# A change to a kernel

A Trainium2 kernel in raw Bass. Each change is traced through the code before it is run; then its result is given, and at the end why.

## The inputs

From the reference program:

~~~python
kernel_name = 'mk_early_fusion_d1_tok_img1024_r4_aae693'
~~~

The reference program's inputs, by name, type and shape:

~~~text
x: float32 [64, 3, 96, 96]
txt: float32 [64, 77, 256]
L0_tok_W: float32 [256, 768]
L0_tok_b: float32 [256]
L0_tok_cls_token: float32 [1, 1, 256]
L0_tok_pos_enc: float32 [1, 37, 256]
L0_attn_W_in: float32 [256, 1024]
L0_attn_conv_w: float32 [512, 4]
L0_attn_conv_b: float32 [512]
L0_attn_W_x: float32 [512, 48]
L0_attn_W_dt: float32 [16, 512]
L0_attn_b_dt: float32 [512]
L0_attn_A_log: float32 [512, 16]
L0_attn_D: float32 [512]
L0_attn_W_out: float32 [512, 256]
L0_ffn_index_b: int32 [512]
L0_ffn_index_t: int32 [512]
L0_ffn_sw1: float32 [128, 256]
L0_ffn_sb1: float32 [128]
L0_ffn_sw2: float32 [128, 256]
L0_ffn_sb2: float32 [128]
L0_ffn_sw3: float32 [256, 128]
L0_ffn_sb3: float32 [256]
L0_ffn_s_ln_g: float32 [128]
L0_ffn_s_ln_b: float32 [128]
L0_ffn_sg_w: float32 [1, 256]
L0_ffn_sg_b: float32 [1]
L0_ffn_eg_w: float32 [8, 256]
L0_ffn_eg_b: float32 [8]
L0_ffn_exp_bias: float32 [8]
L0_ffn_ew1: float32 [8, 128, 256]
L0_ffn_eb1: float32 [8, 128]
L0_ffn_ew2: float32 [8, 128, 256]
L0_ffn_eb2: float32 [8, 128]
L0_ffn_ew3: float32 [8, 256, 128]
L0_ffn_eb3: float32 [8, 256]
L0_ffn_sel_ln_g: float32 [128]
L0_ffn_sel_ln_b: float32 [128]
~~~

## The kernel

This version passes the check below. Parts that the changes do not touch are left out, as marked.

~~~python
from contextlib import ExitStack
import concourse.bass as bass
from concourse import mybir
ALU = mybir.AluOpType
ACT = mybir.ActivationFunctionType
AX = mybir.AxisListType
F32 = mybir.dt.float32
I32 = mybir.dt.int32
P = 128
EPS = 1e-5
BIG = 1e30
A_TOP = -1e-26
ON_POOL = ((2, 5, 8, 10, 12, 14),)
def fusion_kernel(nc, x_patches, txt_t, tok_w, tok_b, cls_t, pos_t, w_in, conv_w, conv_b, w_x, w_dt, b_dt,
                  a_log, d_skip, w_out, index_b, index_t, sw1, sb1, sw2, sb2, sw3, sb3, s_ln_g, s_ln_b,
                  gate_w, sg_b, eg_b, exp_bias, ew1, eb1, ew2, eb2, ew3, eb3, sel_ln_g, sel_ln_b, out):
    GROUPS, _, FK, IMG2 = x_patches.shape
    SEQ = 2
    IMG = IMG2 // SEQ
    TXT = txt_t.shape[-1]
    T = 1 + IMG + TXT
    TOK = SEQ * T
    DM = out.shape[2]
    DC = DM // P
    DI = d_skip.shape[0] * d_skip.shape[1]
    CH = DI // P
    NQ = 4
    DQ = P // NQ
# ... lines 29 to 35 left out
    R = w_dt.shape[0]
    H = sw3.shape[0]
    BATCH = GROUPS * SEQ
    ROWS = BATCH * T
    XRING, SLOTS, HRING = 8, 2, 5
    LEAD = 4
    M = index_b.shape[0] * index_b.shape[1]
    MT = M // P
    E = gate_w.shape[2] - 1
# ... lines 45 to 58 left out
    with ExitStack() as whole:
        def sem(name):
            return whole.enter_context(nc.semaphore(name))
        def sb_in(stack, name, shape, dt=F32):
            return stack.enter_context(nc.sbuf_tensor(name, shape, dt))
        psum = whole.enter_context(nc.psum_tensor("psum", [P, 8, 512], F32))
# ... lines 65 to 75 left out
        with ExitStack() as ctx:
# ... lines 77 to 91 left out
            wout = sb("wout", [P, CH, DM])
# ... lines 93 to 101 left out
            ident = sb("ident", [P, P])
# ... lines 103 to 107 left out
            h0 = sb("h0", [P, HRING, DC, TOK])
# ... lines 109 to 120 left out
            cbc = sb("cbc", [P, 2, NI, TOK])
# ... lines 122 to 139 left out
            e3 = sb("e3", [P, E, DM])
            gw = sb("gw", [P, DC, 1 + E])
            gb = sb("gb", [P, 1 + E])
            xb = sb("xb", [P, E])
            selg = sb("selg", [P, 1])
            selb = sb("selb", [P, 1])
            selb_e = sb("selb_e", [P, E, E])
            prio = sb("prio", [P, E])
# ... lines 148 to 153 left out
            sc = sb("sc", [P, MT, 1 + E])
            biased = sb("biased", [P, MT, E])
            best = sb("best", [P, MT])
            hot = sb("hot", [P, MT, E])
            two = sb("two", [P, MT, 2])
            wts = sb("wts", [P, MT, 2])
# ... lines 160 to 168 left out
            eb3r, eb3x = eb3_rows[:, 0], eb3_rows[:, 1]
            in_delta = delta4[:].rearrange("p h j c t -> p (h j c t)")
            a2 = in_delta[:, 0:2 * E * H].rearrange("p (m e h) -> p m e h", m=2, e=E)
            hg = in_delta[:, 2 * E * H:2 * E * H + MT * DM].rearrange("p (m d) -> p m d", m=MT)
            hot_t = in_delta[0:E, 2 * E * H + MT * DM:2 * E * H + MT * DM + MT * P].rearrange("e (m t) -> e m t", m=MT)
            in_u = u4[:].rearrange("p h j c t -> p (h j c t)")
            at = in_u[:, 0:2 * E * H].rearrange("p (m e h) -> p m e h", m=2, e=E)
            xm = in_u[:, 2 * E * H:2 * E * H + MT * DM].rearrange("p (m d) -> p m d", m=MT)
            in_ring = xr[:].rearrange("p k j t -> p (k j t)")
            a1 = in_ring[:, 0:MT * E * H].rearrange("p (m e h) -> p m e h", m=MT, e=E)
            zt = in_ring[:, MT * E * H:(MT + 2) * E * H].rearrange("p (m e t) -> p m e t", m=2, e=E)
            res = in_ring[:, (MT + 2) * E * H:(MT + 2) * E * H + MT * DM].rearrange("p (m d) -> p m d", m=MT)
            og = bbc[:].rearrange("p a n t -> p (a n t)")[:, 0:MT * DM].rearrange("p (m d) -> p m d", m=MT)
            xmt = cbc[:].rearrange("p a n t -> p (a n t)")[:, 0:DC * MT * P].rearrange("p (k m t) -> p k m t", k=DC, m=MT)
            lnb_row = xr[:, 0, 3, 0:P]
            gw3 = xr[:, 1].rearrange("p j t -> p (j t)")[:, 0:DM]
            flat = psum[:].rearrange("p b t -> p (b t)")
            YB, AB, BB, CB = 4, 5, 6, 7
            def slot(k):
                lo = (k % SLOTS) * 1024
# ... lines 189 to 195 stand in the diff
                return h2[:, g % 2]
            def gate_of(g):
                return {GROUPS - 2: sq[:, 0], GROUPS - 1: xh[:, 0, 0]}.get(g, gate[:])
            def vv_of(g):
                return {GROUPS - 2: sq[:, 1], GROUPS - 1: xh[:, 0, 1]}.get(g, vv[:])
            def ffn_free(e, g):
                if g == GROUPS - 2:
                    e.wait_ge(var_mm, GROUPS)
# ... lines 204 to 210 stand in the diff
                return psum[:, ffn_bank(g), 0:TOK]
            def vvar_ps(g):
                return psum[:, ffn_bank(g), TOK:2 * TOK]
            def f3_ps(g):
                return psum[0:T, ffn_bank(g), 0:SEQ * DM].rearrange("p (s d) -> p s d", s=SEQ)
            dbl_ps = psum[0:2 * NS + R, BB, 0:TOK]
            x2t_ps = psum[:, BB, 0:DC * TOK].rearrange("p (c s t) -> p c s t", c=DC, s=SEQ)
            tok_ps = psum[:, CB, 0:DC * 2 * IMG2].rearrange("p (c h t) -> p c h t", c=DC, h=2)
            var_ps = psum[:, CB, 0:TOK]
            rstd_ps = psum[:, CB, TOK:2 * TOK]
            def x_bank(half):
                return pair((CB, BB)[half])
            def conv_bank(half):
                return pair((CB, BB)[half])
            def z_bank(half):
                return pair((AB, CB)[half])
# ... lines 227 to 240 left out
            gw_in = sem("gw_in")
            ew_in = sem("ew_in")
            eb_in = sem("eb_in")
            pool_c = sem("pool_c")
# ... lines 245 to 250 left out
            xmt_mm = sem("xmt_mm")
            xmt_ev = sem("xmt_ev")
            gate_mm = sem("gate_mm")
            gate_act = sem("gate_act")
            gate_step = sem("gate_step")
# ... lines 256 to 258 left out
            a_done = sem("a_done")
            at_done = sem("at_done")
            shared_done = sem("shared_done")
            ev_done = sem("ev_done")
            est_step = sem("est_step")
            zn_done = sem("zn_done")
            eb3_mm = sem("eb3_mm")
            eb3_done = sem("eb3_done")
# ... lines 267 to 273 left out
            GW = [(gw[:], gate_w), (gb[:, 0:1], sg_b.partition_broadcast(P)), (gb[:, 1:], eg_b.partition_broadcast(P)),
                  (xb[:], exp_bias.partition_broadcast(P)), (selg[:], sel_ln_g), (selb[:], sel_ln_b)]
            GW_IN = 16 * len(GW)
            EW = [(e1[:], ew1), (e2[:], ew2), (e3[:], ew3)]
            EW_IN = 16 * len(EW)
            EB = [(eb1b, eb1.partition_broadcast(P)), (eb2b, eb2.partition_broadcast(P)), (eb3r, eb3)]
            EB_IN = 16 * len(EB)
            GATE_STEPS = 17
# ... lines 282 to 297 left out
            sz_done = sem("sz_done")
# ... lines 299 to 319 left out
            y_done = sem("y_done")
            h2_mm = sem("h2_mm")
            h2_ev = sem("h2_ev")
# ... lines 323 to 328 left out
            x2t_ev = sem("x2t_ev")
# ... lines 330 to 335 left out
            v_done = sem("v_done")
# ... lines 337 to 343 left out
            o_done = sem("o_done")
# ... lines 345 to 364 left out
            def runs(g):
                return not isinstance(g, int) or 0 <= g < GROUPS
# ... lines 367 to 383 left out
            with nc.Block() as block:
# ... lines 385 to 516 left out
                def _(pe):
                    def project(p, bank, at):
                        for c in range(2):
                            for k in range(DC):
                                mm = pe.matmul(bank[:, c], win[:, k, at + c * P:at + (c + 1) * P], xh[:, p, k],
# ... lines 522 to 526 left out
                    def tokens(g, count):
                        pe.wait_ge(xp_in, 16 * (g + count))
                        bank_c(g)
                        for c in range(DC):
                            for k in range(FK):
                                mm = pe.matmul(tok_ps[:, c, g % 2:g % 2 + count].rearrange("p h t -> p (h t)"), tokw[:, k, c * P:(c + 1) * P],
# ... lines 533 to 535 left out
                    def center(g):
                        pe.wait_ge(img_done, g + 1)
                        pe.wait_ge(txt_in, 16 * SEQ * (g + 1))
                        for c in range(DC):
                            for k in range(DC):
                                mm = pe.matmul(pair(CB)[:, c], (cent_d if c == k else neg_mean)[:], h0[:, g % HRING, k],
                                               start=(k == 0), stop=(k == DC - 1))
                        mm.then_inc(cent_mm, 1)
                    def var(g):
                        pe.wait_ge(sq_done, g + 1)
                        for k in range(DC):
                            mm = pe.matmul(var_ps, mean_w[:], sq[:, k], start=(k == 0), stop=(k == DC - 1))
# ... lines 548 to 556 left out
                    def convolve(g, half):
                        pe.wait_ge(xi_ev, 2 * g + 1 + half)
                        for c in range(2):
                            at = 2 * half + c
                            for t in range(TAPS):
                                mm = pe.matmul(conv_bank(half)[:, c].rearrange("p (s t) -> p s t", s=SEQ), conv_d[:, at, t],
# ... lines 563 to 576 left out
                    def proj_bcdt(g, p):
# ... lines 578 to 580 left out
                        for c in range(CH):
                            mm = pe.matmul(dbl_ps, wx[:, c], xs[:, p, c], start=(c == 0), stop=(c == CH - 1))
                        mm.then_inc(dbl_mm, 1)
                    def proj_delta(g):
                        pe.wait_ge(dbl_ev, g + 1)
                        if runs(g - 4):
                            pe.wait_ge(o_done, g - 3)
                        else:
                            need(pe, sz_done, 2 * g - 1)
                        for half in range(2):
                            for c in range(2):
                                mm = pe.matmul(dt_bank(half)[:, c], wdt[32:33 + R, (2 * half + c) * P:(2 * half + c + 1) * P],
                                               dbl[32:33 + R, :], start=True, stop=True)
                            mm.then_inc(dt_mm, 1)
                    def reduce_states(i, k):
                        c, n = k // NI, k % NI
                        y_ps = pair(YB)[:, c % 2]
                        if k % (2 * NI) == 0:
                            need(pe, y_done, CH // 2 * i + c // 2)
# ... lines 600 to 602 left out
                        for j in range(J):
                            mm = pe.matmul(y_ps[j * DQ:(j + 1) * DQ], fold[:], xr[:, k % XRING, j],
                                           start=False, stop=(n == NI - 1))
                        mm.then_inc(red_mm, 1)
                    def out_proj(g):
# ... lines 608 to 624 stand in the diff
                        if runs(g + 3):
# ... lines 626 to 631 stand in the diff
                        mm.then_inc(x2t_mm, 1)
                    def ffn_in(g):
                        pe.wait_ge(x2t_ev, g + 1)
                        if g < GROUPS - 2:
                            pe.wait_ge(h2_ev, g + 2)
# ... lines 637 to 639 left out
                        for a in range(2):
                            for k in range(DC):
                                mm = pe.matmul(f12_ps(g)[:, a], w12[:, k, a * H:(a + 1) * H], x2t[:, k].rearrange("p s t -> p (s t)"),
                                               start=(k == 0), stop=(k == DC - 1))
                        mm.then_inc(f12_mm, 1)
                    def v_center(g):
# ... lines 646 to 653 stand in the diff
                        pe.matmul(vvar_ps(g), mean_w[:], vsq[:], start=True, stop=True).then_inc(vvar_mm, 1)
                    def ffn_out(g):
                        if not isinstance(g, int) or g == 0:
                            pe.wait_ge(bias_in, 16 * 2 * SEQ)
                        elif g == GROUPS - 1:
                            pe.wait_ge(bias_in, 16 * 3 * SEQ)
                        pe.wait_ge(vn_done, g + 1)
                        for s in range(SEQ):
                            pe.matmul(f3_ps(g)[:, s], plus[0:T + 1], h2_of(g)[0:T + 1, s], start=True, stop=False)
                            mm = pe.matmul(f3_ps(g)[:, s], vv_of(g)[:, s * T:(s + 1) * T], w3[:], start=False, stop=True)
                        mm.then_inc(f3_mm, 1)
# ... lines 665 to 673 stand in the diff
                        proj_delta(0)
                        tokens(1, 1)
                        center(1)
# ... lines 677 to 679 left out
                            proj_x(1, 1, half)
                        for half in range(2):
                            convolve(1, half)
# ... lines 683 to 689 stand in the diff
                        v_var(GROUPS - 3)
                        ffn_out(GROUPS - 3)
                    def body(i):
                        p = i % 2
                        if i == -1:
                            return before_first()
# ... lines 696 to 705 stand in the diff
                                tokens(i + 2, 1)
                            if k == 1 and runs(i + 1):
                                proj_bcdt(i + 1, 1 - p)
                            if k == 2 and runs(i + 2):
                                center(i + 2)
                            if k == 3 and runs(i - 3):
                                ffn_out(i - 3)
                            if k == 3 and runs(i + 1):
                                proj_delta(i + 1)
                            if k == 7 and runs(i - 1):
                                out_proj(i - 1)
# ... lines 717 to 755 left out
                    def fold_means():
                        pe.wait_ge(const_in, CONST_IN)
                        pe.wait_ge(const_dve, CONST_DVE)
                        for o in range(DC):
                            for k in range(DC):
                                pe.matmul(psum[:, 0, o * 2 * H:(o + 1) * 2 * H], (cent_d if o == k else neg_mean)[:], w12[:, k],
                                          start=(k == 0), stop=(k == DC - 1))
                        pe.matmul(psum[:, 1, 0:DM], cent_h[:], gw3, start=True, stop=True)
                        pe.matmul(psum[:, 1, DM:2 * DM], lnb_row, w3[:], start=True, stop=True).then_inc(const_pe, 1)
                    over_steps(pe, body, first)
                    ga, gz = GROUPS - 2, GROUPS - 1
                    def turn_rows(m):
                        pe.wait_ge(xm_done, m + 1)
                        if m >= 1:
                            pe.wait_ge(xmt_ev, m)
                        for k in range(DC):
                            mm = pe.transpose(psum[:, YB, k * P:(k + 1) * P], xm[:, m, k * P:(k + 1) * P], ident[:])
# ... lines 773 to 780 stand in the diff
                        mm.then_inc(gate_mm, 1)
                    def hidden(m, j):
                        if m >= 1:
                            pe.wait_ge(a_done, 2 * m - 1 + j)
                        elif j == 0:
# ... lines 786 to 792 stand in the diff
                                               (e1, e2)[j][:, k, half * 512:(half + 1) * 512],
                                               start=(k == 0), stop=(k == DC - 1))
                        mm.then_inc(h12_mm, 1)
                    def turn_hot():
                        pe.wait_ge(gate_step, GATE_STEPS)
                        for m in range(MT):
                            mm = pe.transpose(psum[0:E, CB, m * P:(m + 1) * P], hot[:, m], ident[:])
                        mm.then_inc(hot_mm, 1)
                    def turn_out(m):
# ... lines 802 to 804 left out
                        else:
                            pe.wait_ge(o_done, GROUPS)
                        for x in range(E):
                            mm = pe.transpose(psum[:, 4 + x // 4, (x % 4) * P:(x % 4 + 1) * P], a1[:, m, x], ident[:])
                        mm.then_inc(zt_mm, 1)
                    def expert_out(m):
# ... lines 811 to 814 left out
                        pe.matmul(psum[:, BB + m % 2, 0:DM], hot_t[:, m], eb3x, start=True, stop=False)
                        pe.wait_ge(zt_ev, m + 1)
                        for x in range(E):
                            mm = pe.matmul(psum[:, BB + m % 2, 0:DM], zt[:, m % 2, x], e3[:, x], start=False, stop=(x == E - 1))
                        mm.then_inc(e3_mm, 1)
                    pe.wait_ge(gw_in, GW_IN)
                    v_center(ga)
                    h2_turn(gz)
                    v_var(ga)
# ... lines 824 to 842 stand in the diff
                    hidden(3, 0)
                    hidden(3, 1)
# ... lines 845 to 849 left out
                def _(act):
                    def exps(i, p, k):
# ... lines 852 to 862 left out
                        for j in range(J):
                            ins = nc.scalar.activation(slot(k)[:, j * TOK:(j + 1) * TOK], delta4[:, c // 2, j, c % 2], ACT.Exp,
                                                       scale=a_neg[:, c, j, n:n + 1])
                        ins.then_inc(exp_done, 1)
# ... lines 867 to 882 left out
                    def x_silu(g, p, half):
                        act.wait_ge(conv_mm, 2 * g + 1 + half)
                        need(act, red_mm, UNITS * (g - 2) + (2 * half + 1) * NI + 1)
                        for c in range(2):
                            at = 2 * half + c
                            ins = nc.scalar.activation(xs[:, p, at], conv_bank(half)[:, c], ACT.Silu, bias=cb[:, at:at + 1])
                        ins.then_inc(xs_done, 1)
                    def z_silu(g, p, half):
                        act.wait_ge(z_mm, 2 * g + 1 + half)
                        need(act, y_done, CH // 2 * (g - 2) + half + 1)
                        nc.scalar.activation(sz[:, p, 2 * half:2 * half + 2], z_bank(half), ACT.Silu).then_inc(sz_done, 1)
                    def dbl_copy(g):
                        act.wait_ge(dbl_mm, g + 1)
                        need(act, bc_out, 16 * g)
                        nc.scalar.activation(dbl[0:2 * NS + R, :], dbl_ps, ACT.Copy).then_inc(dbl_ev, 1)
# ... lines 898 to 907 left out
                    def h2_copy(g):
                        act.wait_ge(h2_mm, g + 1)
                        need(act, h2_out, 16 * g)
                        if g < GROUPS - 1:
# ... lines 912 to 918 stand in the diff
                        act.wait_ge(lv2_done, g + 1)
                        nc.scalar.activation(rs2[0:T], lv2[0:T], ACT.Exp, scale=-0.5).then_inc(rs2_done, 1)
                    def h2_scale(g):
                        act.wait_ge(rs2_done, g + 1)
                        need(act, x2t_mm, g)
                        for s in range(SEQ):
                            ins = nc.scalar.activation(h2n[0:T, s], h2_of(g)[0:T, s], ACT.Copy, scale=rs2[0:T, s:s + 1])
                        ins.then_inc(h2n_done, 1)
                    def x2t_copy(g):
                        act.wait_ge(x2t_mm, g + 1)
                        nc.scalar.activation(x2t[:], x2t_ps, ACT.Copy).then_inc(x2t_ev, 1)
                    def ffn_sigmoid(g):
                        act.wait_ge(f12_mm, g + 1)
                        if g < GROUPS - 2:
                            need(act, v_done, g)
# ... lines 934 to 943 left out
                    def ln3_rstd(g):
                        act.wait_ge(vvar_mm, g + 1)
                        nc.scalar.activation(vsq[:], vvar_ps(g), ACT.Ln, bias=eps[:, 0:1], scale=DM / H).then_inc(lv3_done, 1)
                        act.wait_ge(lv3_done, g + 1)
                        nc.scalar.activation(vvar_ps(g), vsq[:], ACT.Exp, scale=-0.5).then_inc(rs3_done, 1)
                    def out_copy(g):
                        act.wait_ge(f3_mm, g + 1)
                        need(act, out_out, 16 * g)
                        nc.scalar.activation(ob[0:T], f3_ps(g), ACT.Copy).then_inc(o_done, 1)
# ... lines 953 to 1052 left out
                    def rows_copy(m):
                        act.wait_ge(xmt_mm, m + 1)
                        nc.scalar.activation(xmt[:, :, m], psum[:, YB, 0:DC * P].rearrange("p (k t) -> p k t", k=DC),
                                             ACT.Copy).then_inc(xmt_ev, 1)
                    def affine(m):
                        act.wait_ge(hot_rs, 4 * m + 4)
                        for x in range(E):
                            ins = nc.scalar.activation(a1[:, m, x], a1[:, m, x], ACT.Identity,
                                                       bias=ebs[:, m, x:x + 1], scale=ers[:, m, x:x + 1])
                        ins.then_inc(zn_done, 1)
                    def zt_copy(m):
                        act.wait_ge(zt_mm, m + 1)
                        if m >= 2:
                            act.wait_ge(e3_mm, m - 1)
                        nc.scalar.activation(zt[:, m % 2].rearrange("p (a e) t -> p a (e t)", a=2), psum[:, 4:6, :],
                                             ACT.Copy, scale=selg[:, 0:1]).then_inc(zt_ev, 1)
                    def gate_silu(m):
                        act.wait_ge(a_done, 2 * m + 1)
                        if m >= 2:
                            act.wait_ge(ev_done, m - 1)
                        nc.scalar.activation(at[:, m % 2], a1[:, m], ACT.Silu).then_inc(at_done, 1)
                    ga, gz = GROUPS - 2, GROUPS - 1
                    ln2_rstd(gz)
                    h2_scale(gz)
                    out_copy(GROUPS - 3)
                    v_square(ga)
                    x2t_copy(gz)
                    ln3_rstd(ga)
                    expert_rstd(0)
                    ffn_sigmoid(gz)
                    expert_rstd(1)
# ... lines 1084 to 1113 stand in the diff
                        v = UNITS * i + k
                        dve.wait_ge(exp_done, v + 1)
                        dve.wait_ge(dbu_done, v + 1)
                        x = xr[:, k % XRING].rearrange("p j t -> p (j t)")
                        nc.vector.tensor_tensor_scan(x if k in on_pool(i) else slot(k), slot(k), x, 0.0,
                                                     ALU.mult, ALU.add).then_inc(scan_done, 1)
                    def times_c(i, p, k):
# ... lines 1121 to 1125 left out
                        nc.vector.tensor_tensor(xr[:, k % XRING], slot(k).rearrange("p (j t) -> p j t", j=J),
                                                cbc[:, p, k % NI].unsqueeze(1).to_broadcast([P, J, TOK]),
                                                ALU.mult).then_inc(c_dve, 1)
                    def y_out(g, p, half):
                        dve.wait_ge(red_mm, UNITS * g + 2 * NI * (half + 1))
                        need(dve, h2_mm, g - 1)
                        nc.vector.tensor_tensor(y[:, p, 2 * half:2 * half + 2], pair(YB), sz[:, p, 2 * half:2 * half + 2],
                                                ALU.mult).then_inc(y_done, 1)
# ... lines 1134 to 1161 left out
                    def ln2_stats(g):
                        dve.wait_ge(h2_ev, g + 1)
                        for s in range(SEQ):
                            ins = nc.vector.bn_stats(st2[0:T, s], h2_of(g)[0:T, s])
# ... lines 1166 to 1169 left out
                    def ln2_moments(g):
                        for s in range(SEQ):
                            ins = nc.vector.bn_aggr(mv2[0:T, s], st2[0:T, s])
                        ins.then_inc(mv2_done, 1)
# ... lines 1174 to 1176 left out
                    def ffn_first(g):
                        dve.wait_ge(fs_done, g + 1)
                        nc.vector.scalar_tensor_tensor(out=gate_of(g), in0=f12_ps(g)[:, 0], scalar=b1[:, 0:1], in1=gate_of(g),
                                                       op0=ALU.add, op1=ALU.mult).then_inc(gate_done, 1)
                    def ffn_second(g):
# ... lines 1182 to 1186 left out
                        nc.vector.scalar_tensor_tensor(out=vv_of(g), in0=f12_ps(g)[:, 1], scalar=b2[:, 0:1], in1=gate_of(g),
                                                       op0=ALU.add, op1=ALU.mult).then_inc(v_done, 1)
                    def v_norm(g):
                        dve.wait_ge(rs3_done, g + 1)
                        nc.vector.tensor_tensor(vv_of(g), vv_of(g), vvar_ps(g), ALU.mult).then_inc(vn_done, 1)
                    def before_first():
                        for half in range(2):
                            first_delta(half)
# ... lines 1195 to 1208 stand in the diff
                        p = i % 2
                        q = 1 - p
# ... lines 1211 to 1214 left out
                        for k in range(UNITS):
# ... lines 1216 to 1229 left out
                            if k == 11 and runs(i):
                                y_out(i, p, 0)
                            if k == 15 and runs(i - 2):
# ... lines 1233 to 1238 stand in the diff
                                ffn_second(i - 2)
                            if k == 15 and runs(i - 1):
                                ln2_stats(i - 1)
                    count = [0]
                    def index(ins):
                        count[0] += 1
                        ins.then_inc(idx_step, 1)
                        dve.wait_ge(idx_step, count[0])
                    def rows():
                        dve.wait_ge(idx_in, 32)
                        index(nc.vector.tensor_copy(pos_f[:], raw[:]))
                        for j, size in ((0, BATCH), (1, T)):
                            index(nc.vector.tensor_scalar(tmp_f[:, j], pos_f[:, j], 0.0, float(size), ALU.is_lt, ALU.mult))
                            index(nc.vector.tensor_tensor(pos_f[:, j], pos_f[:, j], tmp_f[:, j], ALU.add))
# ... lines 1253 to 1309 left out
                    def means_out():
                        dve.wait_ge(const_pe, 1)
                        nc.vector.tensor_copy(w12[:], psum[:, 0, 0:2 * DM].rearrange("p (k h) -> p k h", k=DC)).then_inc(const_ev, 1)
                        nc.vector.tensor_copy(w3[:], psum[:, 1, 0:DM]).then_inc(const_ev, 1)
                        nc.vector.tensor_tensor(b3[:], psum[:, 1, DM:2 * DM], b3[:], ALU.add).then_inc(const_ev, 1)
# ... lines 1315 to 1320 left out
                    def expert_rows(m):
                        dve.wait_ge(mrs_done, m + 1)
                        nc.vector.tensor_scalar(xm[:, m], hg[:, m], mmv[:, m, 0:1], mrs[:, m:m + 1],
                                                ALU.subtract, ALU.mult).then_inc(xm_done, 1)
                    ga, gz = GROUPS - 2, GROUPS - 1
                    ln2_ready(gz)
                    ln2_moments(gz)
                    expert_stats(0)
                    v_norm(ga)
                    expert_stats(1)
                    expert_rows(0)
                    ffn_gate(gz)
                    expert_stats(2)
                    expert_rows(1)
# ... lines 1335 to 1370 stand in the diff
                        nc.vector.tensor_tensor(a.rearrange("p (c e) h -> p c (e h)", c=2), psum[:, 2 * j:2 * j + 2, :],
                                                b.rearrange("p (c n) -> p c n", c=2), ALU.add).then_inc(a_done, 1)
                    def gated(m):
                        dve.wait_ge(at_done, m + 1)
                        dve.wait_ge(a_done, 2 * m + 2)
                        nc.vector.tensor_tensor(a1[:, m], at[:, m % 2], a2[:, m % 2], ALU.mult).then_inc(ev_done, 1)
                    def stats(m):
                        dve.wait_ge(ev_done, m + 1)
                        for x in range(E):
                            ins = nc.vector.bn_stats(est[:, m, x], a1[:, m, x])
                        ins.then_inc(est_step, 1)
                        dve.wait_ge(est_step, 3 * m + 1)
                        for x in range(E):
                            ins = nc.vector.bn_aggr(emv[:, m, x], est[:, m, x])
                        ins.then_inc(est_step, 1)
                        dve.wait_ge(est_step, 3 * m + 2)
                        nc.vector.tensor_scalar(eve[:, m], emv[:, m, :, 1], EPS, None, ALU.add).then_inc(est_step, 1)
                    def shared(m):
                        nc.vector.scalar_tensor_tensor(out=og[:, m], in0=og[:, m], scalar=wts[:, m, 0:1], in1=hg[:, m],
                                                       op0=ALU.mult, op1=ALU.add).then_inc(part_done, 1)
                    def combine(m):
                        dve.wait_ge(part_done, m + 1)
# ... lines 1393 to 1407 stand in the diff
                    for m in range(MT):
                        combine(m)
                @block.gpsimd
                def _(pool):
                    def dbu(i, p, k):
# ... lines 1413 to 1421 left out
                        nc.gpsimd.tensor_tensor(xr[:, k % XRING], u4[:, c // 2, :, c % 2],
                                                bbc[:, p, n].unsqueeze(1).to_broadcast([P, J, TOK]),
                                                ALU.mult).then_inc(dbu_done, 1)
                    def times_c(i, p, k):
# ... lines 1426 to 1428 left out
                        nc.gpsimd.tensor_tensor(xr[:, k % XRING], xr[:, k % XRING],
                                                cbc[:, p, k % NI].unsqueeze(1).to_broadcast([P, J, TOK]),
                                                ALU.mult).then_inc(c_pool, 1)
# ... lines 1432 to 1483 left out
                    def shared_rows():
                        pool.wait_ge(dbu_done, UNITS * GROUPS)
                        pool.wait_ge(out_out, 16 * GROUPS)
                        for m in range(MT):
                            nc.gpsimd.indirect_dma_start(out=og[:, m], out_offset=None, in_=out_rows,
                                                         in_offset=bass.IndirectOffsetOnAxis(ap=row_i[:, m:m + 1], axis=0)
                                                         ).then_inc(og_in, 16)
                    def shared_part():
                        pool.wait_ge(og_in, 16 * MT)
                        nc.gpsimd.tensor_tensor(og, og, hg, ALU.subtract).then_inc(shared_done, 1)
                    def rstd_of(m):
# ... lines 1495 to 1497 left out
                        pool.wait_ge(gate_step, GATE_STEPS)
                        nc.gpsimd.tensor_tensor(ers[:, m], ers[:, m], hot[:, m], ALU.mult).then_inc(hot_rs, 1)
                        pool.wait_ge(hot_rs, 4 * m + 2)
                        nc.gpsimd.tensor_tensor(ebs[:, m], ers[:, m], emv[:, m, :, 0], ALU.mult).then_inc(hot_rs, 1)
                        pool.wait_ge(hot_rs, 4 * m + 3)
                        nc.gpsimd.tensor_scalar(ebs[:, m], ebs[:, m], -1.0, None, ALU.mult).then_inc(hot_rs, 1)
                    def scatter(m):
                        pool.wait_ge(res_done, m + 1)
# ... lines 1506 to 1514 stand in the diff
                    for m in range(MT):
                        scatter(m)
                    pool.wait_ge(scattered, 16 * MT)
def kernel(**inputs):
# ... lines 1519 to 1526 left out
    PATCH, SEQ = 16, 2
    S = HW // PATCH
    G = B // SEQ
    DM = a["tok_W"].shape[0]
    R = a["attn_W_dt"].shape[0]
    E, H, _ = a["ffn_ew1"].shape
# ... lines 1533 to 1558 left out
    T = 1 + S * S + a["txt"].shape[1]
# ... lines 1560 to 1563 left out
~~~

## The check

Each version is built for the chip and then run in the instruction-level simulator with its race detector on. The run must end, and the outputs must be finite and agree with the reference within bounds. A version can fail by a data race, a semaphore race, a deadlock, NaN or inf, wrong values, a read of memory that it has not written, or a refusal by the build. The simulator fills memory that was never written with NaN and refuses most reads of bytes that still belong to an earlier tile.

## Change 1, to the kernel above

~~~diff
--- before.py
+++ after.py
@@ -189,7 +189,8 @@
                 return flat[:, lo:lo + UNIT]
             def pair(bank):
                 return psum[:, bank, 0:2 * TOK].rearrange("p (c t) -> p c t", c=2)
-            h2_ps = psum[0:T, AB, 0:SEQ * DM].rearrange("p (s d) -> p s d", s=SEQ)
+            def h2_ps(g):
+                return psum[0:T, CB if g == GROUPS - 1 else AB, 0:SEQ * DM].rearrange("p (s d) -> p s d", s=SEQ)
             def h2_of(g):
                 if g == GROUPS - 1:
                     return soft[:].rearrange("p c t -> p (c t)")[:, 0:SEQ * DM].rearrange("p (s d) -> p s d", s=SEQ)
@@ -204,7 +205,7 @@
                 elif g == GROUPS - 1:
                     e.wait_ge(z_mm, 2 * GROUPS)
             def ffn_bank(g):
-                return {GROUPS - 2: 2, GROUPS - 1: 3}.get(g, AB)
+                return {GROUPS - 2: 2, GROUPS - 1: BB}.get(g, AB)
             def f12_ps(g):
                 return psum[:, ffn_bank(g), 0:2 * TOK].rearrange("p (a t) -> p a t", a=2)
             def vc_ps(g):
@@ -608,17 +609,33 @@
                         pe.wait_ge(y_done, CH // 2 * (g + 1))
                         if runs(g + 2):
                             pe.wait_ge(delta_done, 2 * g + 5)
-                        elif runs(g + 1):
+                        else:
                             pe.wait_ge(o_done, g - 1)
-                        else:
-                            pe.wait_ge(v_done, g - 1)
                         for s in range(SEQ):
                             for k in range(DC):
-                                pe.matmul(h2_ps[:, s, k * P:(k + 1) * P], h0[:, g % HRING, k, s * T:(s + 1) * T], ident[:],
+                                pe.matmul(h2_ps(g)[:, s, k * P:(k + 1) * P], h0[:, g % HRING, k, s * T:(s + 1) * T], ident[:],
                                           start=(k == 0), stop=False)
                             for c in range(CH):
-                                mm = pe.matmul(h2_ps[:, s], y[:, g % 2, c, s * T:(s + 1) * T], wout[:, c],
+                                mm = pe.matmul(h2_ps(g)[:, s], y[:, g % 2, c, s * T:(s + 1) * T], wout[:, c],
                                                start=False, stop=(c == CH - 1))
+                        mm.then_inc(h2_mm, 1)
+                    def out_first():
+                        g = GROUPS - 1
+                        pe.wait_ge(sz_done, 2 * GROUPS)
+                        pe.wait_ge(y_done, CH // 2 * g + 1)
+                        for s in range(SEQ):
+                            for k in range(DC):
+                                pe.matmul(h2_ps(g)[:, s, k * P:(k + 1) * P], h0[:, g % HRING, k, s * T:(s + 1) * T], ident[:],
+                                          start=(s == 0 and k == 0), stop=False)
+                            for c in range(CH // 2):
+                                pe.matmul(h2_ps(g)[:, s], y[:, g % 2, c, s * T:(s + 1) * T], wout[:, c], start=False, stop=False)
+                    def out_second():
+                        g = GROUPS - 1
+                        pe.wait_ge(y_done, CH // 2 * GROUPS)
+                        for s in range(SEQ):
+                            for c in range(CH // 2, CH):
+                                mm = pe.matmul(h2_ps(g)[:, s], y[:, g % 2, c, s * T:(s + 1) * T], wout[:, c],
+                                               start=False, stop=(s == SEQ - 1 and c == CH - 1))
                         mm.then_inc(h2_mm, 1)
                     def h2_turn(g):
                         pe.wait_ge(h2n_done, g + 1)
@@ -626,6 +643,8 @@
                             pe.wait_ge(delta_done, 2 * g + 8)
                         else:
                             pe.wait_ge(x2t_ev, g)
+                        if g == GROUPS - 2:
+                            pe.wait_ge(eb3_done, 1)
                         for k in range(DC):
                             for s in range(SEQ):
                                 mm = pe.transpose(x2t_ps[:, k, s], h2n[0:T, s, k * P:(k + 1) * P], ident[0:T, 0:T])
@@ -646,8 +665,6 @@
                         pe.wait_ge(v_done, g + 1)
                         if runs(g + 3):
                             pe.wait_ge(sz_done, 2 * g + 7)
-                        elif g == GROUPS - 3:
-                            pe.wait_ge(h2_ev, GROUPS)
                         pe.matmul(vc_ps(g), cent_h[:], vv_of(g), start=True, stop=True).then_inc(vc_mm, 1)
                     def v_var(g):
                         pe.wait_ge(vsq_done, g + 1)
@@ -665,9 +682,9 @@
                     def bias_rows():
                         pe.wait_ge(ew_in, EW_IN)
                         pe.wait_ge(pool_c, 4)
-                        pe.wait_ge(sz_done, 2 * GROUPS)
+                        pe.wait_ge(x2t_ev, GROUPS - 2)
                         for x in range(E):
-                            mm = pe.matmul(psum[0:E, CB, 0:DM], selb_e[:, x], e3[:, x], start=(x == 0), stop=(x == E - 1))
+                            mm = pe.matmul(psum[0:E, BB, 0:DM], selb_e[:, x], e3[:, x], start=(x == 0), stop=(x == E - 1))
                         mm.then_inc(eb3_mm, 1)
                     def before_first():
                         proj_bcdt(0, 0)
@@ -683,7 +700,7 @@
                         for half in range(2):
                             proj_z(0, 0, half)
                     def after_last():
-                        out_proj(GROUPS - 1)
+                        out_second()
                         h2_turn(GROUPS - 2)
                         v_center(GROUPS - 3)
                         ffn_in(GROUPS - 2)
@@ -696,10 +713,12 @@
                         if i == GROUPS:
                             return after_last()
                         for k in range(UNITS):
-                            if i == GROUPS - 1 and k == 13:
+                            if i == GROUPS - 1 and k == 10:
                                 bias_rows()
                             if runs(i):
                                 reduce_states(i, k)
+                            if i == GROUPS - 1 and k == 13:
+                                out_first()
                             if k == 0 and runs(i - 3):
                                 v_center(i - 3)
                             if k == 0 and runs(i + 2):
@@ -773,8 +792,6 @@
                         mm.then_inc(xmt_mm, 1)
                     def gates(m):
                         pe.wait_ge(xmt_ev, m + 1)
-                        if m == 0:
-                            pe.wait_ge(eb3_done, 1)
                         for k in range(DC):
                             mm = pe.matmul(psum[:, CB, m * (1 + E):(m + 1) * (1 + E)], xmt[:, k, m], gw[:, k],
                                            start=(k == 0), stop=(k == DC - 1))
@@ -786,7 +803,7 @@
                             pe.wait_ge(scan_done, UNITS * GROUPS)
                             pe.wait_ge(c_dve, ALL_DVE)
                         else:
-                            pe.wait_ge(o_done, GROUPS)
+                            pe.wait_ge(o_done, GROUPS - 1)
                         for half in range(2):
                             for k in range(DC):
                                 mm = pe.matmul(psum[:, 2 * j + half, :], xmt[:, k, m],
@@ -824,19 +841,18 @@
                     ffn_in(gz)
                     turn_rows(0)
                     ffn_out(ga)
+                    hidden(0, 0)
                     v_center(gz)
-                    turn_rows(1)
-                    hidden(0, 0)
-                    v_var(gz)
-                    turn_rows(2)
-                    turn_rows(3)
-                    ffn_out(gz)
+                    for m in range(1, MT):
+                        turn_rows(m)
                     for m in range(MT):
                         gates(m)
+                    v_var(gz)
                     hidden(0, 1)
                     hidden(1, 0)
+                    ffn_out(gz)
+                    hidden(1, 1)
                     turn_hot()
-                    hidden(1, 1)
                     hidden(2, 0)
                     hidden(2, 1)
                     turn_out(0)
@@ -912,7 +928,7 @@
                             need(act, f3_mm, g - 1)
                         else:
                             act.wait_ge(delta_done, 2 * GROUPS)
-                        nc.scalar.activation(h2_of(g)[0:T], h2_ps, ACT.Copy).then_inc(h2_ev, 1)
+                        nc.scalar.activation(h2_of(g)[0:T], h2_ps(g), ACT.Copy).then_inc(h2_ev, 1)
                     def ln2_rstd(g):
                         act.wait_ge(mv2_done, g + 1)
                         nc.scalar.activation(lv2[0:T], mv2[0:T, :, 1], ACT.Ln, bias=eps[0:T, 0:1]).then_inc(lv2_done, 1)
@@ -1084,30 +1100,31 @@
                     rows_copy(0)
                     out_copy(ga)
                     expert_rstd(2)
+                    rows_copy(1)
                     v_square(gz)
-                    rows_copy(1)
                     expert_rstd(3)
-                    ln3_rstd(gz)
                     rows_copy(2)
                     rows_copy(3)
-                    out_copy(gz)
+                    ln3_rstd(gz)
                     act.wait_ge(gate_step, 1)
                     nc.scalar.activation(sc[:], sc[:], ACT.Exp, scale=-1.0).then_inc(gate_act, 1)
                     act.wait_ge(gate_step, GATE_STEPS - 3)
                     nc.scalar.activation(wts[:], two[:], ACT.Exp).then_inc(gate_act, 1)
+                    out_copy(gz)
                     gate_silu(0)
                     act.wait_ge(hot_mm, 1)
                     nc.scalar.activation(hot_t.rearrange("p m t -> p (m t)"), psum[0:E, CB, :], ACT.Copy).then_inc(hot_ev, 1)
                     gate_silu(1)
                     affine(0)
                     gate_silu(2)
+                    affine(1)
                     zt_copy(0)
-                    affine(1)
                     gate_silu(3)
-                    for m in range(1, MT):
-                        zt_copy(m)
-                        if m + 1 < MT:
-                            affine(m + 1)
+                    affine(2)
+                    zt_copy(1)
+                    affine(3)
+                    zt_copy(2)
+                    zt_copy(3)
                 @block.vector
                 def _(dve):
                     def scan(i, k):
@@ -1195,14 +1212,15 @@
                         image_tokens(1)
                         means_out()
                         normalize(1, 1)
+                    def expert_bias():
+                        dve.wait_ge(eb_in, EB_IN)
+                        dve.wait_ge(eb3_mm, 1)
+                        nc.vector.tensor_tensor(eb3x, psum[0:E, BB, 0:DM], eb3r, ALU.add).then_inc(eb3_done, 1)
                     def after_last():
                         y_out(GROUPS - 1, (GROUPS - 1) % 2, 1)
                         ln2_ready(GROUPS - 2)
                         ln2_moments(GROUPS - 2)
                         ln2_stats(GROUPS - 1)
-                        dve.wait_ge(eb_in, EB_IN)
-                        dve.wait_ge(eb3_mm, 1)
-                        nc.vector.tensor_tensor(eb3x, psum[0:E, CB, 0:DM], eb3r, ALU.add).then_inc(eb3_done, 1)
                         ffn_gate(GROUPS - 2)
                         v_norm(GROUPS - 3)
                     def body(i):
@@ -1233,6 +1251,8 @@
                                 ffn_first(i - 2)
                             if runs(i):
                                 times_c(i, p, k)
+                            if i == GROUPS - 1 and k == 12:
+                                expert_bias()
                             if k == 4 and runs(i - 3):
                                 v_norm(i - 3)
                             if k == 15 and runs(i - 2):
@@ -1335,36 +1355,6 @@
                     expert_stats(3)
                     expert_rows(2)
                     expert_rows(3)
-                    v_norm(gz)
-                    steps = [0]
-                    def choose(ins):
-                        steps[0] += 1
-                        ins.then_inc(gate_step, 1)
-                        dve.wait_ge(gate_step, steps[0])
-                    dve.wait_ge(gate_mm, MT)
-                    dve.wait_ge(gw_in, GW_IN)
-                    choose(nc.vector.tensor_tensor(sc[:], psum[:, CB, 0:MT * (1 + E)].rearrange("p (m e) -> p m e", m=MT),
-                                                 gb[:].unsqueeze(1).to_broadcast([P, MT, 1 + E]), ALU.add))
-                    dve.wait_ge(gate_act, 1)
-                    choose(nc.vector.tensor_scalar(sc[:], sc[:], 1.0, None, ALU.add))
-                    choose(nc.vector.reciprocal(sc[:], sc[:]))
-                    choose(nc.vector.tensor_tensor(biased[:], sc[:, :, 1:], xb[:].unsqueeze(1).to_broadcast([P, MT, E]), ALU.add))
-                    choose(nc.vector.tensor_reduce(best[:], biased[:], AX.X, ALU.max))
-                    choose(nc.vector.tensor_tensor(hot[:], biased[:], best[:].unsqueeze(2).to_broadcast([P, MT, E]), ALU.is_equal))
-                    dve.wait_ge(pool_c, 5)
-                    choose(nc.vector.tensor_tensor(hot[:], hot[:], prio[:].unsqueeze(1).to_broadcast([P, MT, E]), ALU.mult))
-                    choose(nc.vector.tensor_reduce(best[:], hot[:], AX.X, ALU.max))
-                    choose(nc.vector.tensor_tensor(hot[:], hot[:], best[:].unsqueeze(2).to_broadcast([P, MT, E]), ALU.is_equal))
-                    choose(nc.vector.tensor_tensor(biased[:], hot[:], sc[:, :, 1:], ALU.mult))
-                    choose(nc.vector.tensor_reduce(two[:, :, 1:2], biased[:], AX.X, ALU.add))
-                    choose(nc.vector.tensor_copy(two[:, :, 0:1], sc[:, :, 0:1]))
-                    choose(nc.vector.tensor_reduce(best[:], two[:], AX.X, ALU.max))
-                    choose(nc.vector.tensor_tensor(two[:], two[:], best[:].unsqueeze(2).to_broadcast([P, MT, 2]), ALU.subtract))
-                    dve.wait_ge(gate_act, 2)
-                    choose(nc.vector.tensor_reduce(best[:], wts[:], AX.X, ALU.add))
-                    choose(nc.vector.reciprocal(best[:], best[:]))
-                    choose(nc.vector.tensor_tensor(wts[:], wts[:], best[:].unsqueeze(2).to_broadcast([P, MT, 2]), ALU.mult))
-                    assert steps[0] == GATE_STEPS
                     def bias_of(m, j):
                         a, b = ((a1[:, m], eb1b), (a2[:, m % 2], eb2b))[j]
                         dve.wait_ge(h12_mm, 2 * m + j + 1)
@@ -1393,15 +1383,49 @@
                         dve.wait_ge(e3_mm, m + 1)
                         nc.vector.scalar_tensor_tensor(out=res[:, m], in0=psum[:, BB + m % 2, 0:DM], scalar=wts[:, m, 1:2], in1=og[:, m],
                                                        op0=ALU.mult, op1=ALU.add).then_inc(res_done, 1)
+                    steps = [0]
+                    def choose(ins):
+                        steps[0] += 1
+                        ins.then_inc(gate_step, 1)
+                        dve.wait_ge(gate_step, steps[0])
                     bias_of(0, 0)
+                    dve.wait_ge(gate_mm, MT)
+                    dve.wait_ge(gw_in, GW_IN)
+                    choose(nc.vector.tensor_tensor(sc[:], psum[:, CB, 0:MT * (1 + E)].rearrange("p (m e) -> p m e", m=MT),
+                                                 gb[:].unsqueeze(1).to_broadcast([P, MT, 1 + E]), ALU.add))
+                    dve.wait_ge(gate_act, 1)
+                    choose(nc.vector.tensor_scalar(sc[:], sc[:], 1.0, None, ALU.add))
+                    choose(nc.vector.reciprocal(sc[:], sc[:]))
+                    choose(nc.vector.tensor_tensor(biased[:], sc[:, :, 1:], xb[:].unsqueeze(1).to_broadcast([P, MT, E]), ALU.add))
+                    choose(nc.vector.tensor_reduce(best[:], biased[:], AX.X, ALU.max))
+                    choose(nc.vector.tensor_tensor(hot[:], biased[:], best[:].unsqueeze(2).to_broadcast([P, MT, E]), ALU.is_equal))
+                    dve.wait_ge(pool_c, 5)
+                    choose(nc.vector.tensor_tensor(hot[:], hot[:], prio[:].unsqueeze(1).to_broadcast([P, MT, E]), ALU.mult))
+                    choose(nc.vector.tensor_reduce(best[:], hot[:], AX.X, ALU.max))
+                    choose(nc.vector.tensor_tensor(hot[:], hot[:], best[:].unsqueeze(2).to_broadcast([P, MT, E]), ALU.is_equal))
+                    choose(nc.vector.tensor_tensor(biased[:], hot[:], sc[:, :, 1:], ALU.mult))
+                    choose(nc.vector.tensor_reduce(two[:, :, 1:2], biased[:], AX.X, ALU.add))
+                    choose(nc.vector.tensor_copy(two[:, :, 0:1], sc[:, :, 0:1]))
+                    choose(nc.vector.tensor_reduce(best[:], two[:], AX.X, ALU.max))
+                    choose(nc.vector.tensor_tensor(two[:], two[:], best[:].unsqueeze(2).to_broadcast([P, MT, 2]), ALU.subtract))
+                    dve.wait_ge(gate_act, 2)
+                    choose(nc.vector.tensor_reduce(best[:], wts[:], AX.X, ALU.add))
+                    choose(nc.vector.reciprocal(best[:], best[:]))
+                    choose(nc.vector.tensor_tensor(wts[:], wts[:], best[:].unsqueeze(2).to_broadcast([P, MT, 2]), ALU.mult))
+                    assert steps[0] == GATE_STEPS
+                    v_norm(gz)
                     bias_of(0, 1)
-                    gated(0)
+                    bias_of(1, 0)
                     stats(0)
-                    for m in range(1, MT):
-                        bias_of(m, 0)
-                        bias_of(m, 1)
-                        gated(m)
-                        stats(m)
+                    bias_of(1, 1)
+                    bias_of(2, 0)
+                    stats(1)
+                    bias_of(2, 1)
+                    bias_of(3, 0)
+                    stats(2)
+                    bias_of(3, 1)
+                    gated(3)
+                    stats(3)
                     dve.wait_ge(shared_done, 1)
                     for m in range(MT):
                         shared(m)
@@ -1506,9 +1530,16 @@
                         nc.gpsimd.indirect_dma_start(out=out_rows, out_offset=bass.IndirectOffsetOnAxis(ap=to_i[:, m:m + 1], axis=0),
                                                      in_=res[:, m], in_offset=None, bounds_check=ROWS - 1,
                                                      oob_is_err=False).then_inc(scattered, 16)
+                    def gated(m):
+                        pool.wait_ge(at_done, m + 1)
+                        pool.wait_ge(a_done, 2 * m + 2)
+                        nc.gpsimd.tensor_tensor(a1[:, m], at[:, m % 2], a2[:, m % 2], ALU.mult).then_inc(ev_done, 1)
+                    gated(0)
+                    shared_rows()
                     rstd_of(0)
+                    gated(1)
                     rstd_of(1)
-                    shared_rows()
+                    gated(2)
                     rstd_of(2)
                     shared_part()
                     rstd_of(3)
~~~

### Trace

**1. The diff, in order.**
- `h2_ps(g)`: group GROUPS-1 moves from bank AB (5) to CB (7).
- `ffn_bank(GROUPS-1)`: bank 3 becomes BB (6).
- `out_proj`: its tail wait becomes `o_done >= g-1`. New `out_first`/`out_second` split group GROUPS-1.
- `h2_turn(GROUPS-2)` gains `eb3_done >= 1`. `v_center(GROUPS-3)` loses `h2_ev >= GROUPS`.
- `bias_rows`: bank CB to BB, wait `x2t_ev >= GROUPS-2`, moved from k=13 to k=10. `after_last` calls `out_second`; `out_first` runs at k=13.
- `gates(0)` loses `eb3_done`. `hidden(0,1)` waits for `o_done >= GROUPS-1`.
- PE tail: `hidden(0,0)` goes ahead of `v_center(gz)` and `turn_rows(1..3)`; `v_var(gz)`, `ffn_out(gz)`, `turn_hot` move.
- ACT tail: `h2_copy` operand, `rows_copy(1)`, `ln3_rstd(gz)`, `out_copy(gz)`, `affine`, `zt_copy` order.
- DVE: `expert_bias` at k=12; the `choose` chain goes after `bias_of(0,0)`; `gated(0..2)` goes to Pool; new stats order.
- Pool: `gated(0..2)` among `shared_rows` and `rstd_of`.

**2. Split accumulation in CB.** `out_first` starts only at s=0,k=0. By the Trainium skill's PSUM page, that clears the whole bank's bits in the written quadrants, so k=1 and s=1,k=0 overwrite where bits are clear, and later matmuls add. Could another start fall between `out_first` and `out_second`? `bias_rows` now targets BB, and `sz_done >= 2*GROUPS` says the last z banks were read. `out_first` reads only c=0,1 of `y`, written by `y_out(...,0)`, matching `y_done >= CH//2*g+1`. `out_second` waits for the other half. `h2_mm` rises once. Nothing printed disturbs it.

**3. BB for the bias rows and group gz.** The write at k=10 waits for `x2t_ev >= GROUPS-2`. The previous turn, for group GROUPS-4, waits for `delta_done >= 2*g+8` = 2*GROUPS if its hidden condition is `runs(g+3)`; that line, `dt_bank`, and the k of `h2_turn(i-2)` are left out. The DVE read ends at `eb3_done`, which `h2_turn(GROUPS-2)` waits for. `ffn_in(gz)` rewrites BB after `x2t_ev >= GROUPS`. The loads behind `ew_in` and `eb_in` are also unseen, so whether those earlier waits can be met is not decidable here.

**4. Removed waits.** `v_center(GROUPS-3)` needed `h2_ev` because the last h2 tile shared AB; it is in CB now. `gates(0)` writes CB after `h2_turn(gz)`, which waited for `h2n_done >= GROUPS`, hence for ACT's copy out of CB. `hidden(0,1)` writes banks 2 and 3: bank 2's last reader is `out_copy(ga)`, giving `o_done` = GROUPS-1, and bank 3 no longer holds gz. `turn_out(0)` retains `o_done >= GROUPS`, which covers BB before `expert_out(0)`.

**5. What does the moved `hidden(0,0)` read?** Its moving operand is `xmt[:, k, m]` with m=0. The writer is ACT's `rows_copy(0)`: `nc.scalar.activation(xmt[:, :, m], psum[:, YB, ...]).then_inc(xmt_ev, 1)`. So PE needs `xmt_ev >= 1` first.

Before the change the PE order was `turn_rows(0)`, `ffn_out(ga)`, `v_center(gz)`, `turn_rows(1)`, `hidden(0,0)`. `turn_rows(1)` has `if m >= 1: pe.wait_ge(xmt_ev, m)`, that is `xmt_ev >= 1`. That wait protected the read.

After it the order is `turn_rows(0)`, `ffn_out(ga)`, `hidden(0,0)`, `v_center(gz)`, `turn_rows(1)`. The protecting wait now comes two calls too late.

**6. Is there another wait that covers it?**
- `turn_rows(0)` waits for `xm_done >= 1` and skips `xmt_ev`, since m=0.
- `ffn_out(ga)` waits for `vn_done >= GROUPS-1`. That comes from `v_norm(ga)`, which needs `rs3_done` from `ln3_rstd(ga)`. On ACT `ln3_rstd(ga)` stands before `rows_copy(0)`, so it proves nothing about the copy. The `bias_in` arms do not apply to ga.
- `hidden(0,0)` takes the `elif j == 0` arm: `scan_done >= UNITS*GROUPS` and `c_dve >= ALL_DVE`. Both count DVE scan-phase work, unrelated to ACT's copy. Numbering leaves no hidden line: the arm is at 785, and old lines 786 to 792 stand in the diff.

There is also data order: `rows_copy(0)` waits for `xmt_mm >= 1` from `turn_rows(0)` itself, so it starts only after the transposes complete, while PE may already stream into `ffn_out(ga)` and `hidden(0,0)`. PE order does not order an ACT write. The read of `xmt[:, k, 0]` and the write of it are unordered.

The bytes are the view of `cbc`, already filled with C rows by the scan phase. The bad read is therefore not of never-written memory; it is a race, giving wrong values if it loses.

**7. Other matmul readers of `xmt`.** `gates(m)` waits for `xmt_ev >= m+1`. Thus `gates(3)` covers `hidden(0,1)` and all later hidden calls. Only `hidden(0,0)` is exposed.

**8. Shared counter `ev_done`.** Pool increments for m=0,1,2 and DVE for m=3. Could DVE's come early? `stats(2)` waits for `ev_done >= 3` before `bias_of(3,1)` and `gated(3)`. The order of increments is fixed. `bias_of(2,1)` rewrites `a2[:,0]` after `stats(1)` saw `ev_done >= 2`, so `gated(0)` has finished; `bias_of(3,1)` likewise follows `gated(1)`. Pool's operands are all SBUF, hence legal.

**9. Cycle check of the tail.** PE `ffn_out(gz)` needs `v_norm(gz)` on DVE, which follows `choose`; that needs `gate_mm >= 4`, issued earlier on PE, and `gate_act` 1 and 2, issued on ACT before `out_copy(gz)`. `hidden(1,0)` needs `a_done >= 1`, from `bias_of(0,0)` ahead of `choose`. Pool's `shared_rows` needs `out_out` for all groups, which follows `out_copy(gz)`; ACT issues that before `gate_silu(0)`. No cycle appears in the printed lines.

**10. Weighing.** The missing order in steps 5 and 6 exists on every schedule and is fully printed. The early-wait concern of step 3 rests on unseen lines and shows no fault. The forecast is that the race detector reports PE's read of `xmt[:, k, 0]` in `hidden(0,0)` against ACT's write in `rows_copy(0)`.

Verdict before the run: it fails with a data race (chance of passing: 4 in 100).

### Result

The version failed with a data race.

~~~text
RaceCondition: Single-core race (core 0)
WRITE(cbc) without proper synchronization with prior op READ(cbc) which is PE instruction #4899, but this WRITE is only synchronized with PE instructions through #4892.
Prior Instruction I-8216 :  PE Matmult out=[dt.float32@psum_set+512:[[4096, 128], [1, 512]]] in=[dt.float32@e1_set+512:[[2048, 128], [1, 512]], dt.float32@cbc_set:[[1824, 128], [1, 128]]] start_tensor_calc=True stop_tensor_calc=False tile_size=(128, 128) tile_position=(0, 0) 
Current Instruction I-13200 : ACT Activation wait:S[xmt_mm]>=1 out=[dt.float32@cbc_set:[[1824, 128], [512, 2], [1, 128]]] in=[dt.float32@psum_set+2048:[[4096, 128], [1, 256]], 0, 1, 0] func=ActivationFunctionType.Copy  update:S[xmt_ev]++1
~~~

## Trying a fix

Steps 5 and 6 found this fault. PE instruction 4899, I-8216, is the `hidden(0, 0)` read of `cbc` as `xmt`; the ACT write I-13200 is `rows_copy(0)`, ordered only after PE 4892. The `j == 0` arm must wait for `xmt_ev >= 1`, keeping the early call.

~~~diff
--- before.py
+++ after.py
@@ -803,4 +803,5 @@
                             pe.wait_ge(scan_done, UNITS * GROUPS)
                             pe.wait_ge(c_dve, ALL_DVE)
+                            pe.wait_ge(xmt_ev, 1)
                         else:
                             pe.wait_ge(o_done, GROUPS - 1)
~~~

The first `xmt_ev` increment comes from `rows_copy(0)`, so the added wait puts its write before the matmuls. That copy needs only `turn_rows(0)`, issued earlier on PE, and earlier ACT work, so no cycle should arise. The main risk is a second fault hidden behind the race: the moved `gated` calls, the unseen waits of `turn_out`, or the split accumulation in CB. The printed waits cover those, which favours a pass. Chance of passing: 86 in 100.

The patched version passed the check.

The run confirms that the wait removes the reported race and that no second fault shows; the patched version was not run on a chip. The patch cures the fault, giving up only the overlap of `hidden(0, 0)`, and of PE work queued behind it, with the copy. A wait at the call would do too. The forecast's "The printed waits cover those" is false for `turn_out`: lines 802 to 804 are left out, so that part was a guess.

## Why change 1 failed

The deciding rule is that engines order only through semaphores; the Trainium skill's architecture page states it. In the kernel before, `pe.wait_ge(xmt_ev, m)` inside `turn_rows(1)` protected the read. A chip would be harmed: PE could multiply old C rows instead of the transposed rows (not run).

The trace in hindsight. The forecast of the trace was right, and steps 5 and 6 decided it with the true pair. Step 5 is false in "Its moving operand is `xmt[:, k, m]`": the call passes it as the stationary operand, and `e1`, 512 columns, moves. Step 3 is false in "The previous turn, for group GROUPS-4": `x2t_ev >= GROUPS-2` needs the copy of group GROUPS-3, whose turn takes the else arm, `x2t_ev >= GROUPS-3`. Step 3 also calls the condition "hidden", but `if runs(g + 3):` is printed. Its doubts about `dt_bank` and the place of `h2_turn(i-2)` rested on left-out lines; the patched version keeps that code, so its pass settles them for the check only.

To carry over. When work is moved earlier on its queue, list the waits of every call it jumps over: a wait inside a neighbour, such as `xmt_ev` in `turn_rows(1)`, may be what ordered one of the moved reads or writes after an access by another engine or by a DMA. Each such order after another engine's access must still be given by some wait (a barrier's included) that remains ahead of the moved work.
